# A change to a kernel

A Trainium2 kernel in raw Bass for eight cores. Each change is traced through the code before it is run; then its result is given, and at the end why.

## The inputs

From the reference program:

~~~python
kernel_name = 'mk_macaron_d1_jaxref_1024_a3c2a1'
def setup_inputs(seed: int = 0):
    np.random.seed(seed)
    _w = jnp.asarray
    def _L0_attn_setup():
        import jax, jax.numpy as jnp
        import numpy as np
        import math
        N_HEADS, D_HEAD, D_MODEL = (16, 64, 1024)
        B, S = (4, 2048)
        NEG_MASK = -100000.0
        key = jax.random.key(seed)
        ks = jax.random.split(key, 9)
        bound = math.sqrt(6.0 / (D_MODEL + D_HEAD))
        def w(k):
            return jax.random.uniform(k, (N_HEADS, D_MODEL, D_HEAD), jnp.float32, -bound, bound)
        return {'x': jax.random.normal(ks[0], (B, S, D_MODEL), jnp.float32), 'Q_w': w(ks[1]), 'Q_b': jnp.zeros((N_HEADS, D_HEAD), jnp.float32), 'K_w': w(ks[2]), 'K_b': jnp.zeros((N_HEADS, D_HEAD), jnp.float32), 'V_w': w(ks[3]), 'V_b': jnp.zeros((N_HEADS, D_HEAD), jnp.float32), 'O_w': jax.random.uniform(ks[4], (N_HEADS, D_HEAD, D_MODEL), jnp.float32, -bound, bound), 'O_b': jnp.zeros((D_MODEL,), jnp.float32)}
    _L0_attn_in = _L0_attn_setup()
    def _L0_ffn_setup():
        import jax, jax.numpy as jnp
        import numpy as np
        D_MODEL, D_FF, RANK = (1024, 4096, 256)
        B, S = (4, 4096)
        key = jax.random.key(seed)
        ks = jax.random.split(key, 7)
        return {'x': jax.random.normal(ks[0], (B, S, D_MODEL), dtype=jnp.float32), 'U1': jax.random.normal(ks[1], (D_MODEL, RANK), dtype=jnp.float32) * 0.02, 'V1': jax.random.normal(ks[2], (RANK, D_FF), dtype=jnp.float32) * 0.02, 'b1': jnp.zeros((D_FF,), dtype=jnp.float32), 'U2': jax.random.normal(ks[3], (D_FF, RANK), dtype=jnp.float32) * 0.02, 'V2': jax.random.normal(ks[4], (RANK, D_MODEL), dtype=jnp.float32) * 0.02, 'b2': jnp.zeros((D_MODEL,), dtype=jnp.float32)}
    _L0_ffn_in = _L0_ffn_setup()
    _d = {
        "L0_attn_x": _L0_attn_in["x"],
        "L0_attn_Q_w": _L0_attn_in["Q_w"],
        "L0_attn_Q_b": _L0_attn_in["Q_b"],
        "L0_attn_K_w": _L0_attn_in["K_w"],
        "L0_attn_K_b": _L0_attn_in["K_b"],
        "L0_attn_V_w": _L0_attn_in["V_w"],
        "L0_attn_V_b": _L0_attn_in["V_b"],
        "L0_attn_O_w": _L0_attn_in["O_w"],
        "L0_attn_O_b": _L0_attn_in["O_b"],
        "L0_ffn_U1": _L0_ffn_in["U1"],
        "L0_ffn_V1": _L0_ffn_in["V1"],
        "L0_ffn_b1": _L0_ffn_in["b1"],
        "L0_ffn_U2": _L0_ffn_in["U2"],
        "L0_ffn_V2": _L0_ffn_in["V2"],
        "L0_ffn_b2": _L0_ffn_in["b2"],
    }
    _x0 = _d["L0_attn_x"]
    _d["L0_attn_x"] = jax.random.normal(jax.random.fold_in(jax.random.key(seed), 1), (8, 2048, 1024), dtype=_x0.dtype)
    del _x0
    return _d
~~~

## The kernel

This version passes the check below. Parts that the changes do not touch are left out, as marked.

~~~python
import itertools
import numpy as np
import ml_dtypes
import concourse.bass as bass
import concourse.mybir as mybir
from concourse.bass_utils import run_bass_kernel_spmd
F32 = mybir.dt.float32
BF16 = mybir.dt.bfloat16
AF = mybir.ActivationFunctionType
OP = mybir.AluOpType
AX = mybir.AxisListType
S = 2048
D = 1024
NM = D // 128
NP = 8
# ... lines 16 to 18 left out
TC = 512
NCH = S // TC
EPS = 1e-5
KB = 1024
C_B1, C_B2, C_QB, C_KB, C_OB, NCOL = 0, 32, 40, 48, 56, 64
class Queue:
# ... lines 25 to 28 left out
        self.items = []
        self.passed = {}
    def need(self, *tokens):
        for t in tokens:
            if t is None:
                continue
            if isinstance(t, list):
                self.need(*t)
                continue
            sem, val = t
            if self.passed.get(id(sem), 0) >= val:
                continue
            self.passed[id(sem)] = val
            self.items.append(lambda e, sem=sem, val=val: e.wait_ge(sem, val))
    def do(self, fn):
        self.n += 1
        self.items.append(lambda e, fn=fn: fn(e).then_inc(self.sem, 1))
        return (self.sem, self.n)
    def run(self, fn):
        self.items.append(fn)
# ... lines 49 to 53 left out
class Landing:
    def __init__(self, nc, name):
        self.sem = nc.alloc_semaphore("d_" + name)
        self.n = 0
    def load(self, q, out, src):
        self.n += 16
        q.items.append(lambda e, out=out, src=src: e.dma_start(out, src).then_inc(self.sem, 16))
        return (self.sem, self.n)
def build_nc(debug=()):
# ... lines 63 to 70 left out
    d_wq = dram("wq", [NP, 128, NM, 128])
    d_wk = dram("wk", [NP, 128, NM, 128])
    d_wv = dram("wv", [NP, 128, NM, 128])
# ... lines 74 to 77 left out
    d_cf = dram("cf", [128, 2, 128])
# ... lines 79 to 84 left out
    s_mu = dram("smu", [NCH, TC], F32, "Internal")
    dbg = {n: dram("dbg_" + n, [NCH, 128, NM, TC], kind="ExternalOutput") for n in debug}
    PE, ACT, DVE, POOL, SP = (Queue(nc, n) for n in ("pe", "act", "dve", "pool", "sp"))
# ... lines 88 to 93 left out
    def at(name, shape, dt, off):
        return nc.alloc_sbuf_tensor_at(name, [128] + shape, dt, offset=off)
    R_X, R_YB, R_AT = region(64 * KB), region(32 * KB), region(32 * KB)
    R_V, R_QK, R_PT, R_W = region(24 * KB), region(24 * KB), region(8 * KB), region(16 * KB)
    R_SQ, R_RS, R_VAR = region(8 * KB), region(4 * KB), region(4 * KB)
    R_C = region(5 * KB)
    x = at("x", [NCH, NM, TC], F32, R_X)
    yb = at("yb", [NCH, NM, TC], BF16, R_YB)
    attn = at("attn", [NCH, NP, TC], BF16, R_AT)
    sq = at("sq", [NM, TC], BF16, R_SQ)
    rstd = at("rstd", [2, TC], F32, R_RS)
    var = at("var", [2, TC], F32, R_VAR)
    cbf = at("cb", [4, 128], BF16, R_C)
    sel = at("cfs", [2, 128], F32, R_C + KB)
# ... lines 108 to 113 stand in the diff
    mask = cbf[:, 2:4, :]
    epsc = small[:, 0:1]
    b2h = small[:, 1:9]
    nmax = small[:, 9:17]
    ucol = small[:, 17:21]
    nbias = small[:, 21:25]
# ... lines 120 to 125 stand in the diff
    t_cb = ld_cb.load(SP, cbf[:, :, :], d_cb)
    ld_x = [[Landing(nc, f"x{c}{i}") for i in range(4)] for c in range(NCH)]
    t_x = [[None] * 4 for _ in range(NCH)]
    def load_x(c, i):
        t_x[c][i] = ld_x[c][i].load(SP, x[:, c, 2 * i:2 * i + 2, :], d_x[c, :, 2 * i:2 * i + 2, :])
    t_eps = POOL.do(lambda e: e.memset(epsc, EPS))
    def ln_cast(c, i, xb, x_ready, free=None, q=DVE):
        q.need(x_ready, free)
        return q.do(lambda e: e.tensor_copy(xb[:, 2 * i:2 * i + 2, :], x[:, c, 2 * i:2 * i + 2, :]))
    def ln_square(q, i, src, ready, free, buf):
        o, a = buf[:, 2 * i:2 * i + 2, :], src[:, 2 * i:2 * i + 2, :]
        q.need(ready, free)
        if q is ACT:
            return q.do(lambda e: e.activation(o, a, AF.Square))
        return q.do(lambda e: e.tensor_tensor(o, a, a, OP.mult))
    def ln_sum(b, tiles, ready):
        PE.need(bank_free[b])
        t = None
        for m in range(NM):
            PE.need(ready[m // 2])
            f = lambda e, m=m: e.matmul(ps[:, b, :], ones, tiles[:, m, :], start=(m == 0), stop=(m == NM - 1))
            if m < NM - 1:
                PE.run(f)
            else:
                t = PE.do(f)
        return t
# ... lines 152 to 155 left out
        bank_free[b1] = ACT.do(lambda e: e.activation(rstd[:, slot, :], ps[:, b1, :], AF.Square))
# ... lines 157 to 159 left out
        bank_free[b2] = DVE.do(lambda e: e.tensor_tensor(var[:, slot, :], ps[:, b2, :], rstd[:, slot, :], OP.subtract))
# ... lines 161 to 180 left out
        bank_free[b] = t
# ... lines 182 to 192 left out
        bank_free[b] = None
# ... lines 194 to 223 left out
    def ffn_v2(F, c, m, b):
# ... lines 225 to 229 left out
        if m == NM - 1:
            F["qm_free"][c % 2] = t
        DVE.need(t, F["t_b2"], F["t_xin"][c, m])
        t = DVE.do(lambda e: e.scalar_tensor_tensor(
            x[:, c, m, :], ps[:, b, :], F["b2"][:, m:m + 1], x[:, c, m, :], OP.add, OP.add))
        bank_free[b] = t
        return t
    def new_ffn(**kw):
        F = dict(t_pb={}, t_gelu={}, t_u2={}, t_qm={}, pb_free=[None, None], qm_free=[None, None],
                 rstd0_free=None, t_xin={})
# ... lines 240 to 246 stand in the diff
    stg = at("stg", [NST, 1024], F32, R_V)
# ... lines 248 to 256 stand in the diff
    def stage(src):
        i = st_n[0] % NST
        st_n[0] += 1
        SP.need(st_free[i])
        return i, ld_st[i].load(SP, stg[:, i, :], src)
    u1_st = [stage(d_u1[i].rearrange("p c r -> p (c r)")) for i in range(2)]
    for i in range(4):
        load_x(0, i)
    t_cols = ld_cols.load(SP, cols[:, :], d_cols)
    t_of = ld_of.load(SP, onef[:, :], d_of)
    F1 = new_ffn(b2=b2c, u1=u1b, v1=v1b, u2=u2b, v2=v2b, hb=hb, pb=pb, qm=qm, t_v1=[None] * 8, t_u2w=[None] * 8)
# ... lines 268 to 271 left out
    def cast_v1u2(j):
        i, t = w_in["v1", j]
        DVE.need(t)
        st_free[i] = F1["t_v1"][j] = DVE.do(lambda e, i=i: e.tensor_copy(
            v1b[:, j].rearrange("p a f -> p (a f)"), stg[:, i, :]))
        i, t = w_in["u2", j]
        POOL.need(t)
        st_free[i] = F1["t_u2w"][j] = POOL.do(lambda e, i=i: e.tensor_copy(
            u2b[:, 4 * j:4 * j + 4, :].rearrange("p c r -> p (c r)"), stg[:, i, :]))
# ... lines 281 to 283 left out
    def center_v2():
        F1["t_v2"], F1["t_v2r"] = [], []
        for r in range(2):
            i, t_ld = w_in["v2", r]
            POOL.need(t_ld)
            F1["t_v2r"].append(POOL.do(lambda e, i=i, r=r: e.tensor_copy(v2r[:, r, :], stg[:, i, :])))
            DVE.need(t_ld)
# ... lines 291 to 297 stand in the diff
            st_free[i] = [t, F1["t_v2r"][r]]
            t = DVE.do(lambda e, r=r: e.tensor_copy(rmb[:, r, :], rmc[:, r:r + 1].broadcast_to([128, 128])))
            F1["t_v2"].append(t)
    def center_b2():
        DVE.need(t_b2h)
        t = DVE.do(lambda e: e.tensor_reduce(small[:, 37:38], b2h, AX.X, OP.add))
        PE.need(t, t_of, bank_free[6])
        t = PE.do(lambda e: e.matmul(ps[:, 6, 0:1], onef[:, :], small[:, 37:38], start=True, stop=True))
        DVE.need(t)
        t = DVE.do(lambda e: e.tensor_copy(mb2, ps[:, 6, 0:1]))
        bank_free[6] = t
# ... lines 309 to 313 left out
        u1_cast.append(DVE.do(lambda e, i=i: e.tensor_copy(
            u1b[:, 4 * i:4 * i + 4, :].rearrange("p c r -> p (c r)"), stg[:, u1_st[i][0], :])))
# ... lines 316 to 334 left out
        st_free[u1_st[i][0]] = t
    bank_free[0] = t
# ... lines 337 to 349 left out
    for i in range(4):
        t1 = pair_mm(5, lambda k: ones, xb0, i, cast0[i])
        if i == 3:
            t2 = pair_mm(6, lambda k: ones, sq, i, sq0[i])
        for m in range(2):
            tk[m] = pair_mm((7, 3)[m], lambda k, m=m: u1b[:, k, 128 * m:128 * (m + 1)], xb0, i, F1["t_u1"])
        if i < 3:
            pair_mm(6, lambda k: ones, sq, i, sq0[i])
# ... lines 358 to 367 stand in the diff
    ACT.do(lambda e: e.activation(small[:, 25:26], epsc, AF.Gelu_apprx_tanh))
    for j in range(3):
        load_v1u2(j)
    cast_v1u2(0)
    u1_evict(F1, 0, (7, 3), tk, t_r)
    load_v1u2(3)
    for i in range(2):
        load_x(1, i)
    DVE.need(t_cols)
    t_b2h = DVE.do(lambda e: e.tensor_scalar(b2h, cols[:, C_B2:C_B2 + 8], 0.5, None, OP.mult))
    t_yb = [None] * NCH
    sq1 = at("sq1", [NM, TC], BF16, R_W + 8 * KB)
    def ln1_prep(c, i):
        t = ln_cast(c, i, yb[:, c], t_x[c][i])
        L.setdefault(("c", c), []).append(t)
        L.setdefault(("s", c), []).append(ln_square(DVE, i, yb[:, c], t, L.get("sq1f"), sq1))
    def ln1_stat(c, b1, b2):
        a = ln_sum(b1, yb[:, c], L["c", c])
        b = ln_sum(b2, sq1, L["s", c])
        L["sq1f"] = b
        L["v", c] = ln_var(0, b1, a, b2, b, F1["rstd0_free"])
        keep_mean(c, b1, a)
# ... lines 390 to 396 stand in the diff
        t = PE.do(lambda e: e.matmul(ps[:, b, :], rmb[:, 1, :], qm[:, c % 2, 1, :], start=False, stop=True))
# ... lines 398 to 423 stand in the diff
        t = ln_rstd(lo, hi, [L.get(("v", c + 1)), L.get(("v2", c - 1))])
        if c >= 1:
            L["r2", c - 1] = t
        if c + 1 < NCH:
            tk = u1_chunk(F1, c + 1, banks, yb[:, c + 1], None)
            L["u1", c + 1] = tk
            u1_evict(F1, c + 1, banks, tk, t)
    L["u1", 0] = tk
    extra = {}
    def put(c, s, fn, *args):
        extra.setdefault(NF * c + s, []).append(lambda: fn(*args))
# ... lines 435 to 483 left out
    ld_sc = [Landing(nc, f"sc{i}") for i in range(4)]
    t_sc = []
    def keep_weights():
        SP.need(F1["t_v1"], F1["t_u2w"], F1["t_u1"], F1["t_v2r"])
        t_sc.extend([ld_sc[0].load(SP, s_v1, v1b[:, :, :, :]), ld_sc[1].load(SP, s_u2, u2b[:, :, :]),
                     ld_sc[2].load(SP, s_u1, u1b[:, :, :]), ld_sc[3].load(SP, s_v2, v2r[:, :, :])])
    put(1, 9, keep_weights)
    V = [at(f"V{i}", [16, 2, 192], BF16, R_V + 12 * KB * i) for i in range(2)]
    QZ = [at(f"QZ{i}", [2, S], BF16, R_QK + 12 * KB * i) for i in range(2)]
    KM = [at(f"KM{i}", [S], BF16, R_QK + 12 * KB * i + 8 * KB) for i in range(2)]
    pt = at("pt", [4, 2, TC], BF16, R_PT)
    wqk = at("wqk", [2, NM, 128], BF16, R_W)
# ... lines 496 to 502 stand in the diff
    t_w = {}
    wq_free = [None, None]
    wv_free = [None]
    vslot_free = [None, None]
    t_V = {}
    t_QK = {}
# ... lines 509 to 514 stand in the diff
    def soon(ns, fn):
        agenda.append((now[0] + ns, fn))
    def run_due(upto=None):
        t = now[0] if upto is None else upto
        for a in [a for a in agenda if a[0] <= t]:
            agenda.remove(a)
            a[1]()
    def main_bank():
        ab_n[0] += 1
        return 6 + ab_n[0] % 2
    def side_bank():
        return 6 + (ab_n[0] + 1) % 2
    def w_load(i, src, free=None):
        SP.need(w_stage_free[i], free)
        return ld_w[i].load(SP, wst[:, i], src)
    def w_cast(i, t_ld, dst, free):
# ... lines 531 to 539 stand in the diff
            f = lambda e, k=k: e.matmul(ps[:, b, :], wqk[:, which, k, :], yb[:, ch, k, :],
                                        start=(k == 0), stop=(k == NM - 1))
            if k < NM - 1:
                PE.run(f)
                yield 1
            else:
# ... lines 546 to 557 stand in the diff
                r = slice(64 * h, 64 * h + 64)
                toks.append(DVE.do(lambda e, r=r, h=h: e.tensor_scalar(
                    QZ[s][r, h, csl], ps[r, b, :], cols[r, C_QB + p:C_QB + p + 1], None, OP.add)))
        elif q is ACT:
            toks.append(ACT.do(lambda e: e.activation(
                KM[s][:, csl], ps[:, b, :], AF.Identity, bias=cols[:, C_KB + p:C_KB + p + 1])))
        else:
            toks.append(DVE.do(lambda e: e.tensor_scalar(
# ... lines 566 to 573 stand in the diff
                    tn = DVE.do(lambda e, r=r, h=h: e.tensor_tensor(
                        nsq[r, n, :], QZ[s][r, h, csl], QZ[s][r, h, csl], OP.mult))
            else:
                tn = DVE.do(lambda e: e.tensor_tensor(nsq[:, n, :], KM[s][:, csl], KM[s][:, csl], OP.mult))
            L["n", p, which, ch] = (n, tn)
        if p == 0:
            squares()
# ... lines 581 to 593 stand in the diff
        bank_free[b] = t
        L["m", p] = t
        yield 1
    def bound(p):
        DVE.need(L["m", p])
        t = DVE.do(lambda e: e.tensor_reduce(ucol[:, 0:2], nmax.rearrange("p (a b) -> p a b", a=2), AX.X, OP.max))
        DVE.need(t)
        t = DVE.do(lambda e: e.scalar_tensor_tensor(ucol[:, 2:3], ucol[:, 0:1], 1e-12, ucol[:, 1:2],
                                                    OP.max, OP.mult))
        DVE.need(t)
        t = DVE.do(lambda e: e.tensor_scalar(ucol[:, 2:3], ucol[:, 2:3], 1e-30, None, OP.max))
        L["b", p] = t
    def bound_root(p):
        ACT.need(L["b", p])
        t = ACT.do(lambda e: e.activation(ucol[:, 3:4], ucol[:, 2:3], AF.Ln))
        ACT.need(t)
        L["u", p] = ACT.do(lambda e: e.activation(ucol[:, 3:4], ucol[:, 3:4], AF.Exp, scale=0.5))
    def bound_out(p):
        b = side_bank()
        PE.need(L["u", p], bank_free[b], t_cf)
        for h in range(2):
            f = lambda e, h=h: e.matmul(ps[:, b, h:h + 1], sel[:, h, :], ucol[:, 3:4], start=True, stop=True)
            if h == 0:
                PE.run(f)
            else:
                t = PE.do(f)
        DVE.need(t, L.get(("qkend", p - 2)))
        t = DVE.do(lambda e: e.tensor_copy(nbias[:, 2 * (p % 2):2 * (p % 2) + 2], ps[:, b, 0:2]))
# ... lines 622 to 629 stand in the diff
            for k in range(NM):
                f = lambda e, k=k, kt=kt, o=o: e.matmul(
                    ps[:, b, o:o + 256], yb[:, kt // 4, k, 128 * (kt % 4):128 * (kt % 4 + 1)],
                    wvb[:, k, :], start=(k == 0), stop=(k == NM - 1))
                if k < NM - 1:
                    PE.run(f)
                    if k % 2:
                        yield 1
                else:
                    t = PE.do(f)
                    if kt == kt0:
                        yield 1
        DVE.need(t, vslot_free[gr % 2], t_vb[0])
        dst = V[gr % 2][:, kt0:kt0 + 2, :, :].rearrange("p t a (h d) -> p (t a) h d", h=3)[:, :, 0:3:2, :]
        td = DVE.do(lambda e: e.tensor_tensor(
            dst, ps[:, b, :].rearrange("p (a h d) -> p a h d", a=4, h=2),
            vbr[:, :].rearrange("p (a h d) -> p a h d", a=4, h=2), OP.add))
        t_V[gr, kt0] = t_V[gr, kt0 + 1] = td
        bank_free[b] = td
        if kt0 == 14:
            wv_free[0] = t
        yield 1
    def norm_mid(p, main, which):
        u = 0
        for _ in main:
            yield 1
            u += 1
            if u == 4:
                for w, ch in which:
                    yield from norm(p, w, ch)
    def go(gen):
        for _ in gen:
            pass
    def wqk_load(p, which):
        L["wl", p, which] = w_load(which, (d_wq if which == 0 else d_wk)[p])
    def wqk_cast(p, which):
        t_w["qk"[which], p] = w_cast(which, L["wl", p, which], wqk[:, which], wq_free[which])
    def wv_load(gr, j):
        L["vl", gr, j] = w_load(j, d_wv[2 * gr + j])
    def wv_cast(gr, j):
        t_w.setdefault(("v", gr), []).append(
            w_cast(j, L["vl", gr, j], wvb[:, :, 128 * j:128 * (j + 1)], wv_free[0]))
    t_vb = [None]
    def vb_load(gr):
        SP.need(L.get(("vbuse", gr - 1)))
        ld_vb.load(SP, vbr[:, 0:256], d_vb[0:1, 256 * gr:256 * (gr + 1)].partition_broadcast(128))
# ... lines 676 to 682 stand in the diff
            r = slice(64 - 64 * h, 128 - 64 * h)
# ... lines 684 to 744 stand in the diff
    for p in range(NP):
        for it, (c, h) in enumerate(ORDER7 if p == NP - 1 else ORDER):
            n = 2 * c + 2
            for r in range(n):
                steps.append((p, c, h, r, n, 8 * p + it))
    t_s, t_e, t_av = {}, {}, {}
    LR_free = [L["rstd1_free"], L["rstd1_free"]]
    later = {}
    t_at = {}
    LAG = 3
    def tile_cols(c, kt):
        return max(0, 128 * (kt - 4 * c))
    def qk_step(i):
        p, c, h, r, n, it = steps[i]
# ... lines 759 to 765 stand in the diff
        for j in range(2):
            kt = 2 * r + j
            f = lambda e, j=j, kt=kt: e.matmul(
                ps[:, 2 * sl + j, lo:TC], KM[s][:, 128 * kt:128 * (kt + 1)],
                QZ[s][:, h, TC * c + lo:TC * (c + 1)], start=True, stop=True)
            if j == 0:
                PE.run(f)
            else:
# ... lines 774 to 785 stand in the diff
            v = pt[:, i % 4, :, :].rearrange("p a (b t) -> p (a b) t", t=128)[:, f:f + 6:5, :]
            POOL.need(t_e[i])
            L["pt", i] = POOL.do(lambda e, v=v: e.tensor_tensor(v, v, mask, OP.mult))
        if r == n - 1 and (i + 1 == len(steps) or steps[i + 1][0] != p):
            L["qkend", p] = t_e[i]
            qk_free[s] = t
    def av_step(i):
        p, c, h, r, n, it = steps[i]
        gr, pr = p // 2, p % 2
        b = 4 + it % 2
        if r == 0:
            PE.need(bank_free[b])
        PE.need(L["pt", i], [t_V[gr, 2 * r + j] for j in range(2)], t_one)
        t = None
        for j in range(2):
            kt = 2 * r + j
# ... lines 802 to 810 left out
        t_av[i] = t
# ... lines 812 to 821 left out
        def multiply():
            DVE.need(tn, t_sc)
            td = DVE.do(lambda e: e.tensor_tensor(attn[vr, c, p, :], ps[vr, b, :], LR[q][vr, :], OP.mult))
            bank_free[b] = td
            LR_free[q] = td
            t_at[p, c, h] = td
        if i + 1 < len(steps) and steps[i + 1][4] == 2:
            invert()
            later.setdefault(i + LAG + 1, []).append(multiply)
        else:
            later.setdefault(i + LAG + 1, []).append(invert)
            later.setdefault(i + LAG + 2, []).append(multiply)
# ... lines 834 to 839 stand in the diff
        more = p + 2 < NP
        mains = [(lambda w=w, ch=ch: qk_proj(p + 1, w, ch)) for w in range(2) for ch in range(4)]
        if gr < 4:
            mains += [(lambda kt=kt: v_proj(gr, kt)) for kt in range(8 * (p % 2), 8 * (p % 2) + 8, 2)]
        after = {}
        if new:
            def new_v():
                vb_load(gr)
                for j in range(2):
                    wv_load(gr, j)
            after[-1] = new_v
            after[3] = lambda: [wv_cast(gr, j) for j in range(2)]
        if more:
            after[4] = lambda: wqk_load(p + 2, 0)
# ... lines 854 to 859 stand in the diff
        def one_norm(n):
            nonlocal root_at, bank_at
            if ("n", p + 1, n // 4, n % 4) not in L:
                run_due(1e12)
            yield from norm(p + 1, n // 4, n % 4)
            bank_at = now[0] + 1300
            if n == 7:
                bound(p + 1)
                root_at = now[0] + 2300
        def small(n, u):
            nonlocal root_at
            if pend and now[0] >= max(bank_at, square_at.get(pend[0], 1e12)) and (u <= 5 or n >= 9):
                yield from one_norm(pend.pop(0))
            elif root_at is not None and ("u", p + 1) not in L and now[0] >= root_at:
                bound_root(p + 1)
                root_at += 900
            elif root_at is not None and ("u", p + 1) in L and now[0] >= max(root_at, bank_at) and u <= 5:
                root_at = None
                yield from bound_out(p + 1)
        for n, mk in enumerate(mains):
            u = 0
# ... lines 881 to 887 stand in the diff
                square_at[n] = now[0] + (3800 if n < 4 else 2900)
            if n in after:
                after[n]()
        while pend:
            yield from one_norm(pend.pop(0))
        if ("b", p + 1) in L and ("u", p + 1) not in L:
            bound_root(p + 1)
        if p + 1 not in t_nb:
            yield from bound_out(p + 1)
        if gr < 4 and p % 2:
            L["vbuse", gr] = t_V[gr, 15]
# ... lines 899 to 909 left out
    F2 = new_ffn(b2=b2h, t_b2=t_b2h, u1=u1c, v1=v1c, u2=u2c, v2=v2c, hb=hb2, pb=pb2, qm=qm2)
# ... lines 911 to 940 left out
        bank_free[b] = t
# ... lines 942 to 1022 left out
    win, acc, want, share = None, 0, 0, {}
    def spread(p, first, last, units):
        spare = []
        for k in range(first, last):
            i = 40 * p + k
            r, n = steps[i][3:5]
            act = 580 if r == n - 1 else 1020
            pe = 218 if r == n - 1 else 431
            for d, t in ((0, 600), (1, 620)):
                j = i - LAG - d
                if j >= 0 and steps[j][3] == steps[j][4] - 1:
                    act += t
            if i >= LAG:
                r, n = steps[i - LAG][3:5]
                pe += 218 if r == n - 1 else 380 if r == n - 2 else 431
            spare.append(act - pe)
        lo, hi = -2000.0, 8000.0
        for _ in range(60):
            mid = (lo + hi) / 2
            lo, hi = (mid, hi) if sum(max(0.0, mid + v) for v in spare) < 216.0 * units else (lo, mid)
        f = [max(0.0, hi + v) / 216.0 for v in spare]
        f = [0.5 * f[j] + 0.25 * (f[max(j - 1, 0)] + f[min(j + 1, len(f) - 1)]) for j in range(len(f))]
        return dict(zip(range(first, last), itertools.accumulate(f)))
    def pull(upto):
        nonlocal acc
        while acc < upto:
            got = next(win, None)
            if not got:
                return
            acc += got
            now[0] += 216 * got
            run_due()
    for i in range(len(steps) + LAG + 3):
        if i < len(steps):
            p, c, h, r, n, it = steps[i]
            k = i - 40 * p
            if k == 0:
                if win is not None:
                    pull(10 ** 6)
                if p == NP - 1:
                    L["ybend"] = wq_free
                    L["qk6"] = qk_free[1]
                    L["xb3f", 0] = qk_free[1]
                    L["xb3f", 1] = wos_free
# ... lines 1067 to 1077 stand in the diff
                    t_c0[0] = 1e12
            if (p, k) == (NP - 1, 9):
# ... lines 1080 to 1085 stand in the diff
            pull(10 ** 6)
            for b in range(4):
                bank_free[b] = t_e[len(steps) - 1 - (1 if (len(steps) - 1) % 2 != b // 2 else 0)]
            win, acc = tail7(), 0
        for fn in later.pop(i, []):
            fn()
        tight = False
        if LAG <= i < len(steps) + LAG:
            j = i - LAG
            tight = steps[j][3] == 0 and j > 0 and steps[j - 1][4] == 2 and i < len(steps)
        if tight:
            pull(want)
# ... lines 1098 to 1101 left out
        elif len(steps) <= i < len(steps) + LAG:
            pull((14, 28, 42)[i - len(steps)])
    ACT.do(lambda e: e.activation(small[:, 25:26], epsc, AF.Gelu_apprx_tanh))
    go(win)
    F2["t_v2"] = None
    SP.need(t_av[len(steps) - 1], t_at[7, 3, 1])
    F2["t_v2"] = ld_sc[3].load(SP, v2c[:, :, :], s_v2)
    F2["qm_free"] = [[t_av[len(steps) - 1]], [t_av[len(steps) - 1]]]
    for g in range(-4, 0):
        F2["t_u2"][g] = t_av[len(steps) - 1]
    F2["pb_free"][1] = wos_free
    ld_out = Landing(nc, "out")
    mu2 = at("mu2", [2, TC], F32, R_V + 20 * KB)
# ... lines 1115 to 1121 stand in the diff
        F2["t_xin"][c, m] = POOL.do(lambda e: e.tensor_tensor(
            x[:, c, m, :], x[:, c, m, :], mu2[:, c % 2, :], OP.add))
    def out_tile(c, m, b):
        t = ffn_v2(F2, c, m, b)
        SP.need(t)
        ld_out.load(SP, d_out[c, :, m, :], x[:, c, m, :])
    def f2_stat(c, b1, b2):
        a = ln_sum(b1, xb3[c % 2], L["c3", c])
        b = ln_sum(b2, sq, L["s3", c])
        L["sq3f"] = b
        L["v3", c] = ln_var(0, b1, a, b2, b, F2["rstd0_free"])
# ... lines 1133 to 1154 left out
    SP.need((ld_out.sem, ld_out.n))
# ... lines 1156 to 1200 left out
~~~

## The check

Each version is built for the chip and then run in the instruction-level simulator with its race detector on. The run must end, and the outputs must be finite and agree with the reference within bounds. A version can fail by a data race, a semaphore race, a deadlock, NaN or inf, wrong values, a read of memory that it has not written, or a refusal by the build. The simulator fills memory that was never written with NaN and refuses most reads of bytes that still belong to an earlier tile. The race detector takes semaphore waits and drains, with what follows from them, as order. Queue order serves between TensorE's matmuls and transposes, except in the row-tile case below; on another engine it does not order a compute instruction's write after an earlier compute instruction's read, whatever the distance. It also counts as data races, when nothing orders them, two engines on one PSUM bank and 32-partition quadrant, reads included; two matmuls from different row tiles of one tiling mode into one bank and quadrant; and two Pool instructions in which different Q7 cores both read or both write the same 16 partitions, the cores being counted from each operand's start partition. A wait on an engine's compute instruction covers its earlier compute instructions. Most reads of SBUF or PSUM bytes last written under another tensor's name are refused, padding included.

## Change 1, to the kernel above

~~~diff
--- before.py
+++ after.py
@@ -108,6 +108,7 @@
     cols = at("cols", [NCOL], F32, R_C + 2 * KB)
     small = at("small", [40], F32, R_C + 2 * KB + 256)
     onef = at("onef", [128], F32, R_C + 2 * KB + 448)
+    small2 = at("small2", [16], F32, R_C + 2 * KB + 960)
     vbr = at("vbr", [512], F32, R_C + 3 * KB)
     ones = cbf[:, 0, :]
     blk2 = cbf[:, 1, :]
@@ -120,6 +121,9 @@
     b2c = small[:, 26:34]
     mb2 = small[:, 34:35]
     rmc = small[:, 35:37]
+    nb0 = small2[:, 0:8]
+    uc0 = small2[:, 8:12]
+    km0 = small2[:, 12:16]
     ps = nc.alloc_psum_tensor("ps", [128, 8, 512], F32)
     bank_free = {b: None for b in range(8)}
     ld_cb, ld_cf, ld_of, ld_cols, ld_vb = (Landing(nc, n) for n in ("cb", "cf", "of", "cols", "vb"))
@@ -240,7 +244,7 @@
         F.update(kw)
         return F
     u1b = at("u1b", [NM, RK], BF16, R_PT)
-    v2b = at("v2b", [2, D], BF16, R_PT + 4 * KB)
+    v2b = at("v2b", [2, D], BF16, R_V + 16 * KB)
     v1b = at("v1b", [8, 2, 512], BF16, R_AT)
     u2b = at("u2b", [NF, RK], BF16, R_AT + 16 * KB)
     NST = 6
@@ -248,9 +252,11 @@
     hb = at("hb", [4, TC], BF16, R_QK)
     pb = at("pb", [2, 2, TC], BF16, R_QK + 4 * KB)
     qm = at("qm", [2, 2, TC], BF16, R_QK + 8 * KB)
-    mu = at("mu", [2, TC], F32, R_QK + 20 * KB)
+    mu01 = at("mu01", [2, TC], F32, R_QK + 20 * KB)
+    mu23 = at("mu23", [2, TC], F32, R_V + 20 * KB)
+    mu = [mu01[:, 0, :], mu01[:, 1, :], mu23[:, 0, :], mu23[:, 1, :]]
     v2r = at("v2r", [2, D], BF16, R_W)
-    rmb = at("rmb", [2, 128], BF16, R_V + 23 * KB)
+    rmb = at("rmb", [2, 128], BF16, R_V + 15 * KB)
     ld_st = [Landing(nc, f"st{i}") for i in range(NST)]
     st_free = [None] * NST
     st_n = [0]
@@ -291,7 +297,7 @@
             t = DVE.do(lambda e, i=i, r=r: e.tensor_reduce(rmc[:, r:r + 1], stg[:, i, :], AX.X, OP.add))
             DVE.need(t)
             t = DVE.do(lambda e, r=r: e.tensor_scalar(rmc[:, r:r + 1], rmc[:, r:r + 1], 1.0 / D, None, OP.mult))
-            DVE.need(t, st_free[5])
+            DVE.need(t, st_free[3], st_free[4])
             t = DVE.do(lambda e, i=i, r=r: e.tensor_scalar(
                 v2b[:, r, :], stg[:, i, :], rmc[:, r:r + 1], None, OP.subtract))
             F1["t_v2"].append(t)
@@ -358,10 +364,10 @@
     sq_free = t2
     t_r = ln_rstd(0, 1, ln_var(0, 5, t1, 6, t2, None))
     t_mu = {}
-    ld_mu = [Landing(nc, f"mu{i}") for i in range(2)]
+    ld_mu = [Landing(nc, f"mu{i}") for i in range(NCH)]
     def keep_mean(c, b, tok):
-        DVE.need(tok, L.get(("mud", c - 2)))
-        t_mu[c] = DVE.do(lambda e: e.tensor_copy(mu[:, c % 2, :], ps[:, b, :]))
+        DVE.need(tok, st_free[5] if c >= 2 else None)
+        t_mu[c] = DVE.do(lambda e: e.tensor_copy(mu[c], ps[:, b, :]))
         bank_free[b] = [bank_free[b], t_mu[c]]
     L = {"sqf": sq_free, ("c", 0): cast0}
     keep_mean(0, 5, t1)
@@ -390,7 +396,7 @@
     def x_center(c, m):
         POOL.need(t_mu[c], L["c", c][m // 2])
         F1["t_xin"][c, m] = POOL.do(lambda e: e.tensor_tensor(
-            x[:, c, m, :], x[:, c, m, :], mu[:, c % 2, :], OP.subtract))
+            x[:, c, m, :], x[:, c, m, :], mu[c], OP.subtract))
     def mean_out(c, b):
         PE.need(F1["t_qm"][c], F1["t_v2"], bank_free[b])
         PE.run(lambda e: e.matmul(ps[:, b, :], rmb[:, 0, :], qm[:, c % 2, 0, :], start=True, stop=False))
@@ -398,26 +404,32 @@
         F1["qm_free"][c % 2] = t
         DVE.need(t, F1["t_b2"], [F1["t_xin"][c, m] for m in range(NM)])
         t = DVE.do(lambda e: e.scalar_tensor_tensor(
-            mu[0:1, c % 2, :], ps[0:1, b, :], mb2[0:1, :], mu[0:1, c % 2, :], OP.add, OP.add))
+            mu[c][0:1], ps[0:1, b, :], mb2[0:1, :], mu[c][0:1], OP.add, OP.add))
         bank_free[b] = t
         SP.need(t)
-        L["mud", c] = ld_mu[c % 2].load(SP, s_mu[c:c + 1, :], mu[0:1, c % 2, :])
+        L["mud", c] = ld_mu[c].load(SP, s_mu[c:c + 1, :], mu[c][0:1])
     def ln2_tile(c, m, b):
         t = ffn_v2(F1, c, m, b)
         if m % 2:
-            q = ACT if c == NCH - 1 else POOL
-            L.setdefault(("s2", c), []).append(ln_square(q, m // 2, x[:, c], t, L["sqf"], sq))
+            def square():
+                q = ACT if c == NCH - 1 else POOL
+                L.setdefault(("s2", c), []).append(ln_square(q, m // 2, x[:, c], t, L["sqf"], sq))
+            if c == NCH - 1:
+                soon(1500, square)
+            else:
+                square()
     def ln2_stat(c, b):
         L["sqf"] = t = ln_sum(b, sq, L["s2", c])
         DVE.need(t, L.get("rstd1_free"))
         bank_free[b] = L["v2", c] = DVE.do(lambda e: e.tensor_copy(var[:, 1, :], ps[:, b, :]))
-    def ln2_scale(c, m, q=DVE):
+    def ln2_scale(c, m, q=DVE, slot=1):
         q.need(L["r2", c], L["u1", c])
-        t = q.do(lambda e: e.tensor_tensor(yb[:, c, m, :], x[:, c, m, :], rstd[:, 1, :], OP.mult))
+        t = q.do(lambda e: e.tensor_tensor(yb[:, c, m, :], x[:, c, m, :], rstd[:, slot, :], OP.mult))
         L.setdefault(("y", c), []).append(t)
         if m == NM - 1:
             t_yb[c] = L["y", c]
-            L["rstd1_free"] = L["y", c]
+            if slot == 1:
+                L["rstd1_free"] = L["y", c]
     def f1_break(c, banks):
         lo = 0 if c + 1 < NCH else 1
         hi = 2 if c >= 1 else 1
@@ -496,7 +508,7 @@
     wvb = at("wvb", [NM, 256], BF16, R_W + 4 * KB)
     wst = at("wst", [2, NM, 128], F32, R_W + 8 * KB)
     nsq_a = at("nsq_a", [8, TC], BF16, R_SQ)
-    nsq_b = at("nsq_b", [4, TC], BF16, R_PT)
+    nsq_b = at("nsq_b", [3, TC], BF16, R_V + 12 * KB)
     LR = [at("LR0", [TC], F32, R_RS + 2 * KB), at("LR1", [TC], F32, R_VAR + 2 * KB)]
     ld_w = [Landing(nc, f"w{i}") for i in range(2)]
     w_stage_free = [None, None]
@@ -509,6 +521,8 @@
     qk_free = [None, None]
     t_nb = {}
     nsq_free = [t_sc] * 8
+    nsqb_free = [None] * 3
+    nsqb_n = [0]
     ab_n = [0]
     now = [0.0]
     agenda = []
@@ -531,9 +545,9 @@
         POOL.need(t_ld, free)
         w_stage_free[i] = POOL.do(lambda e: e.tensor_copy(dst, wst[:, i]))
         return w_stage_free[i]
-    def qk_proj(p, which, ch, q=DVE):
+    def qk_proj(p, which, ch, q=DVE, b=None):
         s = (p + 1) % 2
-        b = main_bank()
+        b = main_bank() if b is None else b
         PE.need(t_w["qk"[which], p], t_yb[ch], bank_free[b])
         t = None
         for k in range(NM):
@@ -546,12 +560,16 @@
                 t = PE.do(f)
         if ch == NCH - 1:
             wq_free[which] = t
-        n = 4 * which + ch if p else 2 * (ch % 2) + which
-        nsq = nsq_b if p == 0 else nsq_a
+        if p == 0:
+            n = nsqb_n[0] % 3
+            nsqb_n[0] += 1
+        else:
+            n = 4 * which + ch
+        nsq, nfree = (nsq_b, nsqb_free) if p == 0 else (nsq_a, nsq_free)
         csl = slice(TC * ch, TC * (ch + 1))
         q.need(t, qk_free[s], t_cols)
         if p == 0 and which == 1:
-            q.need(L["mud", 2 if ch < 2 else 3])
+            q.need(L["mud", 0 if ch < 2 else 1])
         toks = []
         if which == 0:
             for h in range(2):
@@ -566,8 +584,9 @@
                 KM[s][:, csl], ps[:, b, :], cols[:, C_KB + p:C_KB + p + 1], None, OP.add)))
         bank_free[b] = toks[-1]
         t_QK.setdefault(p, []).extend(toks)
+        t_QK[p, which, ch] = toks
         def squares():
-            DVE.need(toks, nsq_free[n])
+            DVE.need(toks, nfree[n] if p or nfree[n] else st_free[3])
             if which == 0:
                 for h in range(2):
                     r = slice(64 * h, 64 * h + 64)
@@ -581,13 +600,13 @@
         else:
             soon(1300, squares)
         yield 1
-    def norm(p, which, ch):
+    def norm(p, which, ch, b=None):
         n, tn = L["n", p, which, ch]
-        nsq = nsq_b if p == 0 else nsq_a
-        b = side_bank()
+        nsq, nfree = (nsq_b, nsqb_free) if p == 0 else (nsq_a, nsq_free)
+        b = side_bank() if b is None else b
         PE.need(tn, bank_free[b])
         t = PE.do(lambda e: e.matmul(ps[:, b, :], blk2, nsq[:, n, :], start=True, stop=True))
-        nsq_free[n] = t
+        nfree[n] = t
         DVE.need(t)
         j = 4 * which + ch
         t = DVE.do(lambda e: e.tensor_reduce(nmax[:, j:j + 1], ps[:, b, :], AX.X, OP.max))
@@ -622,8 +641,47 @@
         bank_free[b] = t
         t_nb[p] = t
         yield 1
-    def v_proj(gr, kt0):
-        b = main_bank()
+    def bound0(cs):
+        for c in cs:
+            kc = km0[:, c:c + 1]
+            DVE.need(L["m", 0])
+            if c == 0:
+                t = DVE.do(lambda e, kc=kc: e.tensor_copy(kc, nmax[:, 4:5]))
+            else:
+                t = DVE.do(lambda e, c=c, kc=kc: e.tensor_tensor(kc, km0[:, c - 1:c], nmax[:, 4 + c:5 + c], OP.max))
+            DVE.need(t)
+            t = DVE.do(lambda e, c=c, kc=kc: e.scalar_tensor_tensor(
+                uc0[:, c:c + 1], nmax[:, c:c + 1], 1e-12, kc, OP.max, OP.mult))
+        DVE.need(t)
+        v = uc0[:, cs[0]:cs[-1] + 1]
+        L["b0", cs[0]] = DVE.do(lambda e: e.tensor_scalar(v, v, 1e-30, None, OP.max))
+    def bound0_root(cs):
+        v = uc0[:, cs[0]:cs[-1] + 1]
+        ACT.need(L["b0", cs[0]])
+        t = ACT.do(lambda e: e.activation(v, v, AF.Ln))
+        ACT.need(t)
+        L["u0", cs[0]] = ACT.do(lambda e: e.activation(v, v, AF.Exp, scale=0.5))
+    def bound0_out(cs):
+        b, n = side_bank(), len(cs)
+        v = uc0[:, cs[0]:cs[-1] + 1]
+        PE.need(L["u0", cs[0]], bank_free[b], t_cf)
+        for h in range(2):
+            f = lambda e, h=h: e.matmul(ps[:, b, n * h:n * h + n], sel[:, h, :], v, start=True, stop=True)
+            if h == 0:
+                PE.run(f)
+            else:
+                t = PE.do(f)
+        DVE.need(t)
+        t = DVE.do(lambda e: e.tensor_copy(
+            nb0.rearrange("p (h c) -> p h c", h=2)[:, :, cs[0]:cs[-1] + 1],
+            ps[:, b, 0:2 * n].rearrange("p (h c) -> p h c", h=2)))
+        bank_free[b] = t
+        for c in cs:
+            t_nb0[c] = t
+        yield 1
+    t_nb0 = {}
+    def v_proj(gr, kt0, b=None):
+        b = main_bank() if b is None else b
         PE.need(t_w["v", gr], t_yb[kt0 // 4], bank_free[b])
         for kt in (kt0, kt0 + 1):
             o = 256 * (kt - kt0)
@@ -676,7 +734,7 @@
         t_vb[0] = ld_vb.load(SP, vbr[:, 256:512], d_vb[0:1, 256 * gr:256 * (gr + 1)].partition_broadcast(128))
     t_one, t_z = [], []
     def v_ones(i):
-        POOL.need(st_free, L.get(("rmb", i)))
+        POOL.need(st_free, L.get(("v1f", i)))
         t_one.append(POOL.do(lambda e: e.memset(V[i][:, :, :, 64:128], 1.0)))
     def q_zeros(i):
         for h in range(2):
@@ -684,61 +742,102 @@
             POOL.need(POOL.drained())
             t_z.append(POOL.do(lambda e, h=h, r=r: e.memset(QZ[i][r, h, :], 0.0)))
         POOL.need(POOL.drained())
-    def first_loads():
+    first = [(d_wq, 0, wqk[:, 0]), (d_wk, 0, wqk[:, 1]), (d_wv, 0, wvb[:, :, 0:128]), (d_wv, 1, wvb[:, :, 128:256])]
+    t_first = {}
+    def first_load(n):
+        i = n % 3
+        SP.need(st_free[i])
+        t_first[n] = ld_st[i].load(SP, stg[:, i, :], first[n][0][first[n][1]].rearrange("p a f -> p (a f)"))
+    def first_cast(n):
+        i = n % 3
+        POOL.need(t_first[n], t_sc)
+        dst = first[n][2]
+        st_free[i] = POOL.do(lambda e: e.tensor_copy(dst, stg[:, i, :].rearrange("p (a f) -> p a f", a=NM)))
+        if n < 2:
+            t_w["qk"[n], 0] = st_free[i]
+        else:
+            t_w.setdefault(("v", 0), []).append(st_free[i])
+    def first_stage():
         w_stage_free[0] = w_stage_free[1] = L["sq1f"]
         for w in range(2):
-            wqk_load(0, w)
-        vb_load(0)
+            wqk_load(1, w)
     t_cf = []
-    put(1, 20, v_ones, 0)
-    put(2, 20, q_zeros, 1)
-    put(3, 1, first_loads)
-    put(3, 1, lambda: t_cf.append(ld_cf.load(SP, sel[:, :, :], d_cf)))
-    for w in range(2):
-        put(3, 6 + w, wqk_cast, 0, w)
-    for j in range(2):
-        put(3, 10, wv_load, 0, j)
-        put(3, 17, wv_cast, 0, j)
-    put(3, 23, lambda: [go(v_proj(0, kt)) for kt in (0, 2)])
-    put(3, 24, lambda: [wqk_load(1, w) for w in range(2)])
+    for n in range(3):
+        put(1, 10, first_load, n)
+    put(1, 12, vb_load, 0)
+    put(1, 12, lambda: t_cf.append(ld_cf.load(SP, sel[:, :, :], d_cf)))
+    for n in range(4):
+        put(2, n, first_cast, n)
+        if n == 0:
+            put(2, 0, first_load, 3)
+    put(2, 4, v_ones, 0)
+    put(2, 5, q_zeros, 1)
+    put(2, 22, first_stage)
+    put(2, 18, lambda: go(qk_proj(0, 0, 0, b=5)))
+    put(2, 25, lambda: go(qk_proj(0, 1, 0, b=7)))
+    put(2, 27, lambda: go(norm(0, 0, 0, 5)))
+    put(2, 28, lambda: go(norm(0, 1, 0, 6)))
+    put(2, 29, lambda: go(v_proj(0, 0, 7)))
+    put(2, 31, lambda: go(v_proj(0, 2, 5)))
+    put(3, 16, lambda: go(qk_proj(0, 0, 1, b=5)))
+    put(3, 19, lambda: go(qk_proj(0, 1, 1, b=6)))
+    put(3, 21, lambda: go(norm(0, 0, 1, 7)))
+    put(3, 23, lambda: go(v_proj(0, 4, 5)))
+    put(3, 24, lambda: go(v_proj(0, 6, 7)))
+    put(3, 25, lambda: go(norm(0, 1, 1, 6)))
+    put(3, 27, bound0, (0, 1))
     vslot_free = [t_one, t_one]
     stream(F1, NCH)
-    qk_free[1] = t_z[:2]
     POOL.need(F1["t_u2"][127], F1["t_gelu"][127])
     q_zeros(0)
-    go(qk_proj(0, 0, 0))
-    for m in range(NM):
-        ln2_tile(3, m, (5, 3, 4, 0, 1, 2)[m % 6])
-    mean_out(3, 5)
-    L["rmb", 1] = F1["qm_free"][1]
-    for kt in (4, 6):
-        go(v_proj(0, kt))
-    go(qk_proj(0, 1, 0, ACT))
-    L["sqf"] = t = ln_sum(3, sq, L["s2", 3])
-    ACT.need(t, t_eps, L["rstd1_free"])
-    bank_free[3] = t = ACT.do(lambda e: e.activation(var[:, 1, :], ps[:, 3, :], AF.Ln, bias=epsc))
-    ACT.need(t)
-    L["r2", 3] = ACT.do(lambda e: e.activation(rstd[:, 1, :], var[:, 1, :], AF.Exp, scale=-0.5))
-    go(norm_mid(0, qk_proj(0, 0, 1), [(0, 0)]))
-    for m in range(NM):
-        ln2_scale(3, m, POOL if m % 2 else DVE)
-    go(norm_mid(0, qk_proj(0, 1, 1, ACT), [(1, 0)]))
-    go(norm_mid(0, qk_proj(0, 0, 2), [(0, 1)]))
-    go(norm_mid(0, qk_proj(0, 1, 2, ACT), [(1, 1)]))
-    go(norm_mid(0, v_proj(0, 8), [(0, 2)]))
-    go(v_proj(0, 10))
-    go(norm_mid(0, qk_proj(0, 0, 3), [(1, 2)]))
-    wqk_cast(1, 0)
-    go(qk_proj(0, 1, 3, ACT))
-    wqk_cast(1, 1)
-    v_ones(1)
-    go(norm_mid(0, v_proj(0, 12), [(0, 3)]))
-    go(norm_mid(0, v_proj(0, 14), [(1, 3)]))
-    bound(0)
-    bound_root(0)
-    L["vbuse", 0] = t_V[0, 15]
-    go(bound_out(0))
-    qk_free[0] = t_z[2:]
+    for b in range(3):
+        bank_free[b] = [F1["t_gelu"][g] for g in range(125, 128) if g % 3 == b]
+    bound0_root((0, 1))
+    def bridge():
+        yield from bound0_out((0, 1))
+        for m in range(NM):
+            ln2_tile(3, m, main_bank())
+            yield 1
+            yield 1
+        mean_out(3, main_bank())
+        L["v1f", 1] = [F1["qm_free"][1], L["mud", 2], L["mud", 3]]
+        qk_free[0] = [t_z[2:], F1["qm_free"][1]]
+        yield 1
+        yield 1
+        yield from qk_proj(0, 0, 2)
+        yield from qk_proj(0, 1, 2, ACT)
+        if len(L["s2", 3]) < 4:
+            run_due(1e12)
+        b = main_bank()
+        L["sqf"] = t = ln_sum(b, sq, L["s2", 3])
+        def root():
+            ACT.need(t, t_eps, F1["rstd0_free"])
+            bank_free[b] = tl = ACT.do(lambda e: e.activation(var[:, 0, :], ps[:, b, :], AF.Ln, bias=epsc))
+            ACT.need(tl)
+            L["r2", 3] = ACT.do(lambda e: e.activation(rstd[:, 0, :], var[:, 0, :], AF.Exp, scale=-0.5))
+            for m in range(NM):
+                ln2_scale(3, m, POOL if m % 2 else DVE, 0)
+        for m in range(NM):
+            yield 1
+        root()
+        yield from norm_mid(0, v_proj(0, 8), [(0, 2)])
+        yield from norm_mid(0, v_proj(0, 10), [(1, 2)])
+        bound0((2,))
+        soon(1500, lambda: bound0_root((2,)))
+        yield from qk_proj(0, 0, 3)
+        wqk_cast(1, 0)
+        if ("u0", 2) not in L:
+            run_due(1e12)
+        yield from bound0_out((2,))
+        yield from qk_proj(0, 1, 3, ACT)
+        wqk_cast(1, 1)
+        yield from norm_mid(0, v_proj(0, 12), [(0, 3)])
+        yield from norm_mid(0, v_proj(0, 14), [(1, 3)])
+        bound0((3,))
+        soon(1500, lambda: bound0_root((3,)))
+        L["vbuse", 0] = t_V[0, 15]
+        L["v1f", 1].append(nsqb_free)
+        v_ones(1)
     ORDER = [(0, 0), (1, 0), (0, 1), (1, 1), (2, 0), (2, 1), (3, 0), (3, 1)]
     ORDER7 = [(0, 0), (0, 1), (1, 0), (1, 1), (2, 0), (2, 1), (3, 0), (3, 1)]
     steps = []
@@ -759,7 +858,9 @@
         s = (p + 1) % 2
         lo = 256 if r == n - 1 else 0
         sl = i % 2
-        PE.need(t_e.get(i - 2), t_QK[p])
+        if p == 0:
+            PE.need(t_z, t_QK[0, 0, c], [t_QK[0, 1, j] for j in range(c + 1)])
+        PE.need(t_e.get(i - 2), t_QK[p] if p else None)
         if i < 2:
             PE.need(bank_free[2 * sl], bank_free[2 * sl + 1])
         t = None
@@ -774,12 +875,13 @@
                 t = PE.do(f)
         now[0] += 218 if r == n - 1 else 431
         t_s[i] = t
-        ACT.need(t, t_av.get(i - 4), t_nb[p])
+        ACT.need(t, t_av.get(i - 4), t_nb[p] if p else t_nb0[c])
+        bias = nbias[:, 2 * (p % 2) + h:2 * (p % 2) + h + 1] if p else nb0[:, 4 * h + c:4 * h + c + 1]
         if i < 4:
             ACT.need(t_sc)
         t_e[i] = ACT.do(lambda e: e.activation(
             pt[:, i % 4, :, lo:TC], ps[:, 2 * sl:2 * sl + 2, lo:TC], AF.Exp,
-            bias=nbias[:, 2 * (p % 2) + h:2 * (p % 2) + h + 1], scale=0.125))
+            bias=bias, scale=0.125))
         L["pt", i] = t_e[i]
         if r >= n - 2:
             f = 0 if r == n - 2 else 2
@@ -834,6 +936,10 @@
         if i + 1 == len(steps) or steps[i + 1][0] != p:
             if p % 2:
                 vslot_free[gr % 2] = [t]
+    def bound0_last():
+        if ("u0", 3) not in L:
+            run_due(1e12)
+        yield from bound0_out((3,))
     def window(p):
         gr = p // 2 + 1
         new = p % 2 == 0 and gr < 4
@@ -854,6 +960,8 @@
             after[6] = lambda: wqk_cast(p + 2, 0)
             after[8] = lambda: wqk_load(p + 2, 1)
             after[10] = lambda: wqk_cast(p + 2, 1)
+        if p == 0:
+            yield from bridge()
         if -1 in after:
             after[-1]()
         pend, square_at, bank_at, root_at = list(range(8)), {}, 0.0, None
@@ -881,7 +989,9 @@
             for _ in mk():
                 yield 1
                 u += 1
-                if u < 8:
+                if p == 0 and n == 0 and u == 7:
+                    yield from bound0_last()
+                elif u < 8:
                     yield from small(n, u)
             bank_at = now[0] + (2300 if n < 4 else 1500)
             if n < 8:
@@ -1067,11 +1177,12 @@
                 win = window(p) if p < NP - 1 else window7()
                 acc = 0
                 if p == 0:
-                    share = spread(p, 4, 39, 96 + 9)
+                    share = {k: 6.0 * (k + 1) for k in range(12)}
+                    share.update({k: 72 + v for k, v in spread(p, 12, 37, 24 + 96 + 9).items()})
                 elif p < NP - 2:
-                    share = spread(p, 0, 39, 96 + 9)
+                    share = spread(p, 0, 37, 96 + 9)
                 elif p == NP - 2:
-                    share = spread(p, 0, 37, 64 + 9 + 3)
+                    share = spread(p, 0, 35, 64 + 9)
                 else:
                     share = {k: min(14, 1.8 * k) for k in range(9)}
                     share.update({k: 14 + v for k, v in spread(p, 9, 40, 210).items()})
@@ -1080,6 +1191,8 @@
                 t_c0[0] = 0.0
             if (p, k) in hooks:
                 hooks[p, k]()
+            while p == 0 and c not in t_nb0:
+                pull(acc + 1)
             qk_step(i)
             want = share.get(k, 0)
         elif i == len(steps):
@@ -1115,7 +1228,7 @@
     ld_mu2 = [Landing(nc, f"mu2{i}") for i in range(2)]
     t_mu2 = {}
     def mean_load(c):
-        SP.need(L["mud", 2], L["mud", 3], t_av[len(steps) - 1], [F2["t_xin"][c - 2, m] for m in range(NM)] if c >= 2 else None)
+        SP.need(L["mud", c], t_av[len(steps) - 1], [F2["t_xin"][c - 2, m] for m in range(NM)] if c >= 2 else None)
         t_mu2[c] = ld_mu2[c % 2].load(SP, mu2[:, c % 2, :], s_mu[c:c + 1, :].partition_broadcast(128))
     def mean_in(c, m):
         POOL.need(t_mu2[c], L["c3", c][m // 2], t_x2[c][m])
~~~

### Trace

1. The hunks in order.
- `small2` (64 B) at R_C+2KB+960, holding `nb0`, `uc0`, `km0`.
- `v2b` moves to R_V+16KB, `rmb` to R_V+15KB; `mu` is split into `mu01` (R_QK+20KB) and `mu23` (R_V+20KB).
- `center_v2` waits on st_free[3], [4]; `keep_mean` waits on st_free[5] for c≥2; there are four `ld_mu` semaphores.
- `ln2_tile` defers the chunk 3 squares; `ln2_scale` gains a slot.
- `nsq_b` gets 3 slots at R_V+12KB; `qk_proj`, `norm`, `v_proj` take a bank; `bound0*` is new.
- First weights go through `stg` slots 0–2; projections move into the stream; the chunk 3 tail becomes `bridge()`, run inside window(0).
- `qk_step` waits per chunk and uses a per-chunk bias; shares and `mean_load` change.

2. Space. `small2` ends at 2KB+960+64 = 3KB, where `vbr` starts; `onef` ends at 448+512 = 960. R_V: `nsq_b` takes 12–15KB, `rmb` 15–15.5, `v2b` 16–20, `mu23` 20–24. These are disjoint from each other and all lie in V[1] (12–24KB). V[0] takes 0–12KB, which is stg slots 0–2.

3. Is slot 3/4/5 staging finished when these overwrite it? `DVE.need(t, st_free[3], st_free[4])` stands before both the `v2b` and `rmb` writes. With two u1 stages and then v1/u2 pairs, slot 3 ends with u2 6, and slots 4 and 5 with v1 7 and u2 7. The order of the stage calls is left out; the old wait on st_free[5] already needed j=7 cast by then. `mu23` takes st_free[5]. A first use of an `nsq_b` slot takes st_free[3], and first_load uses only slots 0–2.

4. `nsq_b` rotation: q0→0, k0→1, q1→2, k1→0, q2→1, k2→2, q3→0, k3→1. k1 at (3,19) waits on norm(0,0,0) from (2,27). q2 waits on norm k0, k2 on norm q1 from (3,21), q3 on norm k1 from (3,25), k3 on norm q2 inside v_proj 8. Each norm is issued before its slot is reused, so `nfree[n]` holds the right token.

5. Are V[1]'s bytes free at `v_ones(1)`? It needs st_free and L["v1f",1] = [qm_free[1], mud 2, mud 3, nsqb_free]. `mean_out(3)` is the last PE reader of `rmb` and follows the last `v2b` matmul. Each mud follows the DVE update that waited on all `t_xin` Pool reads. nsqb_free is appended after the last norm. V writes by `v_proj(1,…)` wait on `t_one`, the same list object, which by then includes v_ones(1).

6. The line `qk_free[1] = t_z[:2]` is gone, so projection 0 writes QZ[1] with no wait on the zeros. The projection writes r = 64h..64h+64, the zeros the other half: no shared bytes. The reader has `PE.need(t_z, …)`. KM[1] ch 0,1 cover 20–22KB (mu01 row 0) and ch 2,3 cover 22–24KB (row 1). The new test waits on mud 0 and mud 1 to match. KM[0] over `qm` is guarded by `qk_free[0] = [t_z[2:], F1["qm_free"][1]]`, set before any p=1 projection.

7. First weights. Casts wait on `t_first` and `t_sc`, so the v2r store is done before `wqk` lands on it. first_load 3 follows cast 0 within (2,0). `v_ones(0)` at (2,4) follows cast 3 at (2,3) and takes all st_free. No printed tensor holds R_W+4..8KB before `wvb`.

8. Does wst at (2,22) collide with `sq1`? `w_stage_free = L["sq1f"]` is only the latest ln_sum issued. If ln1_stat(3) came after s=22 in chunk 2, the load would race with squares. Those puts are left out. f1_break(2) forces the stat before chunk 2 ends, and nothing printed places it after 22. This stays open. The same holds for t_yb[0] by (2,18) and t_yb[1] by (3,16).

9. Chunk 3 norm in slot 0. `root()` waits on the PE sum and `rstd0_free`, whose evictions waited on the ACT rstd, so old reads of var/rstd slot 0 are over. LR0/LR1 lie on slot 1, with LR_free now from chunk 2's scales, which waited on r2. F2's later ACT write to slot 0 waits on a PE sum, and PE earlier waited on t_yb[3]. That order is transitive.

10. PSUM. Steps 0 and 1 use banks 0–3, with 4/5 for AV. Banks 0–2 get gelu tokens: 126→0, 127→1, 125→2. Banks 3 and 4 no longer serve ln2_tile(3), so their first score/AV matmuls rest on bank_free from the qm eviction, a left-out line. Bridge users take 6/7 through main/side. Between ln_sum and `root()` only bare yields run, so bank b is not handed on with its stale token.

11. `bound0`: nmax[c] is q's, nmax[4+c] k's; km0 is a running maximum, right for causal keys. Each DVE dependence has `DVE.need(t)`. For c=2 the wait on the later L["m",0] covers km0[1]. `nb0` is laid out (h c) and read at 4h+c. Matmul columns n·h..n·h+n do not overlap, both with start, and the Trainium skill on PSUM says start clears written-bits, not data. Norms of p=1 overwrite nmax only after PE passed bound0_last (at u==7 of main 0), which waited on ACT and so on the DVE reads.

12. Issue counts. Bridge yields 1+16+2+16+8+9+9+8+1+8+9+9 = 96 = 72+24, matching the shares. c=2 begins at k=12 and c=3 at 24; `while p == 0 and c not in t_nb0` pulls until the bias is set. V tiles 8–11 are issued before bound0((2,)), and 12–15 before bound0_last, so no key is missing. Waits name tokens already issued, so no cycle arises.

13. Remaining. Deferred squares bind their own c, m, t; `run_due(1e12)` completes four before the sum. `nsq_a` over `sq` follows PE projections later than that sum. wqk_cast(1,w) follows projection 3 through wq_free. `pt` over `u1b` waits on t_sc and a PE token; `v2b` is no longer there. mean_load waits on mud c, each on its own semaphore.

14. No fault closes from the printed lines. The forecast is a pass. The riskiest new access is V[1] over `v2b`, `rmb`, `mu23` and `nsq_b`, closed by `POOL.need(st_free, L.get(("v1f", i)))`. The leading doubt is a data race from hidden placement: `sq1f` at (2,22), or banks 3/4.

Verdict before the run: it passes the check (chance of passing: 73 in 100).

### Result

The version passed the check.

## Why change 1 passed

A near version failed with a semaphore race:

~~~text
SemaphoreRace: Activation (I-5870) waits for semaphore $133 d_mu1 >= 16, which can be met by SP (I-174) (incremented it to 16) and also by SP (I-181) (incremented it to 32): on hardware the wait may pass after either.
~~~

From that version to this one:

~~~diff
--- before.py
+++ after.py
@@ -365,5 +365,5 @@
     t_r = ln_rstd(0, 1, ln_var(0, 5, t1, 6, t2, None))
     t_mu = {}
-    ld_mu = [Landing(nc, f"mu{i}") for i in range(2)]
+    ld_mu = [Landing(nc, f"mu{i}") for i in range(NCH)]
     def keep_mean(c, b, tok):
         DVE.need(tok, st_free[5] if c >= 2 else None)
@@ -408,5 +408,5 @@
         bank_free[b] = t
         SP.need(t)
-        L["mud", c] = ld_mu[c % 2].load(SP, s_mu[c:c + 1, :], mu[c][0:1])
+        L["mud", c] = ld_mu[c].load(SP, s_mu[c:c + 1, :], mu[c][0:1])
     def ln2_tile(c, m, b):
         t = ffn_v2(F1, c, m, b)
@@ -1229,5 +1229,5 @@
     t_mu2 = {}
     def mean_load(c):
-        SP.need(L["mud", 2], L["mud", 3], t_av[len(steps) - 1], [F2["t_xin"][c - 2, m] for m in range(NM)] if c >= 2 else None)
+        SP.need(L["mud", c], t_av[len(steps) - 1], [F2["t_xin"][c - 2, m] for m in range(NM)] if c >= 2 else None)
         t_mu2[c] = ld_mu2[c % 2].load(SP, mu2[:, c % 2, :], s_mu[c:c + 1, :].partition_broadcast(128))
     def mean_in(c, m):
~~~

The riskiest point is the change of `mu` from two reused rows to four. Before, `DVE.need(tok, L.get(("mud", c - 2)))` made chunk 3's refill, and so its store, wait for chunk 1's store. The projections waited for `mud` 2 or 3, the later store on each shared semaphore, so both increments had to arrive.

The change drops that refill wait, and `q.need(L["mud", 0 if ch < 2 else 1])` now waits for the earlier store, because `KM[1]` lies on `mu01`. In the near version `ld_mu[c % 2]` still put chunks 1 and 3 on `d_mu1`. The Activation wait for `d_mu1 >= 16`, which in the printed lines is first made by `qk_proj(0, 1, 2, ACT)`, could then be met by I-174 or I-181, the two SP stores.

Here `range(NCH)` and `ld_mu[c]` give every store its own semaphore, so 16 has one meaning. `mean_load` follows with `L["mud", c]`. Its write over `mu23` is also ordered after stores 2 and 3: `v_ones(1)` waits on them, and the last AV matmul follows through `t_one`.

The deciding rule comes from the message; the Trainium skill on DMA likewise wants one semaphore per in-flight slot, since two transfers sharing one can fill the count early.

On a chip. No chip run of this version is shown, and a pass in the simulator leaves that open.

The trace in hindsight. The forecast was right. Step 13 comes nearest with "each on its own semaphore", and step 6 sees the projections now wait for `mud` 0 and 1. But no step asks whether two stores could meet one threshold once the `mud` c-2 wait was gone; the four semaphores are noted, the need for them is not tested, and step 14 looks for the risk elsewhere. Recounts agree: 96 bridge units, c=2 at k=12, c=3 at k=24, and the `nsq_b` slots 0, 1, 2, 0, 1, 2, 0, 1.

Step 3 rests on a staging order left out, as step 8 does for `sq1f` at (2,22) and `t_yb`, and step 10 for banks 3 and 4. The pass settles those doubts for the simulated run only.

To carry over. When a buffer is split and a reuse wait goes with it, check every DMA semaphore that the wait also kept to one transfer at a time. If a second store on that semaphore is now ordered neither after a wait for the earlier count nor after the first store's increment, that wait for the earlier count is ambiguous.
